# Order of the drain steps after the last batch tile in a software-pipelined, hand-synchronised embedding, two-layer interaction and MLP kernel

A Trainium2 kernel in raw Bass, reviewed for correctness before it was run.

## The reference

~~~python
import numpy as np
import jax
import jax.numpy as jnp
def _softmax(x, axis=-1):
    return jax.nn.softmax(x, axis=axis)
def _gelu(x):
    return jax.nn.gelu(x, approximate=True)
def _silu(x):
    return jax.nn.silu(x)
def _sigmoid(x):
    return jax.nn.sigmoid(x)
def _layernorm(x, axis=-1, eps=1e-05):
    m = jnp.mean(x, axis=axis, keepdims=True)
    v = jnp.var(x, axis=axis, keepdims=True)
    return (x - m) / jnp.sqrt(v + eps)
def _scatter_add(tgt, idx, src, axis=0):
    return tgt.at[idx].add(src)
def _segment_sum(src, seg, n):
    return jax.ops.segment_sum(src, seg, n)
kernel_name = 'mk_dlrm_tower_d1_rec_r8_6d6032'
def setup_inputs(seed: int=0):
    np.random.seed(seed)
    _w = jnp.asarray
    def _rec_inputs():
        import jax
        import jax.numpy as jnp
        _tk = jax.random.key(seed)
        dense_ctx = jax.random.normal(jax.random.fold_in(_tk, 190), (1024, 16), jnp.float32)
        ids = jnp.stack([jax.random.randint(jax.random.fold_in(_tk, 200 + f), (1024,), 0, v, jnp.int32) for f, v in enumerate([12500, 12500, 125000, 125000, 12500, 1000, 12500, 1000, 125000, 1000, 125000, 12500, 12500, 12500, 125000, 1250, 125000, 1000, 1250, 12500, 125000, 1250, 1250, 125000, 125000, 125000, 1250, 125000, 1000, 1250, 1250, 12500, 125000, 1250, 1250, 12500, 1250, 125000, 1000])], axis=1)
        tbl_0 = 0.05 * jax.random.normal(jax.random.fold_in(_tk, 500 + 0), (12500, 16), jnp.float32)
        tbl_1 = 0.05 * jax.random.normal(jax.random.fold_in(_tk, 500 + 1), (12500, 16), jnp.float32)
        tbl_2 = 0.05 * jax.random.normal(jax.random.fold_in(_tk, 500 + 2), (125000, 16), jnp.float32)
        tbl_3 = 0.05 * jax.random.normal(jax.random.fold_in(_tk, 500 + 3), (125000, 16), jnp.float32)
        tbl_4 = 0.05 * jax.random.normal(jax.random.fold_in(_tk, 500 + 4), (12500, 16), jnp.float32)
        tbl_5 = 0.05 * jax.random.normal(jax.random.fold_in(_tk, 500 + 5), (1000, 16), jnp.float32)
        tbl_6 = 0.05 * jax.random.normal(jax.random.fold_in(_tk, 500 + 6), (12500, 16), jnp.float32)
        tbl_7 = 0.05 * jax.random.normal(jax.random.fold_in(_tk, 500 + 7), (1000, 16), jnp.float32)
        tbl_8 = 0.05 * jax.random.normal(jax.random.fold_in(_tk, 500 + 8), (125000, 16), jnp.float32)
        tbl_9 = 0.05 * jax.random.normal(jax.random.fold_in(_tk, 500 + 9), (1000, 16), jnp.float32)
        tbl_10 = 0.05 * jax.random.normal(jax.random.fold_in(_tk, 500 + 10), (125000, 16), jnp.float32)
        tbl_11 = 0.05 * jax.random.normal(jax.random.fold_in(_tk, 500 + 11), (12500, 16), jnp.float32)
        tbl_12 = 0.05 * jax.random.normal(jax.random.fold_in(_tk, 500 + 12), (12500, 16), jnp.float32)
        tbl_13 = 0.05 * jax.random.normal(jax.random.fold_in(_tk, 500 + 13), (12500, 16), jnp.float32)
        tbl_14 = 0.05 * jax.random.normal(jax.random.fold_in(_tk, 500 + 14), (125000, 16), jnp.float32)
        tbl_15 = 0.05 * jax.random.normal(jax.random.fold_in(_tk, 500 + 15), (1250, 16), jnp.float32)
        tbl_16 = 0.05 * jax.random.normal(jax.random.fold_in(_tk, 500 + 16), (125000, 16), jnp.float32)
        tbl_17 = 0.05 * jax.random.normal(jax.random.fold_in(_tk, 500 + 17), (1000, 16), jnp.float32)
        tbl_18 = 0.05 * jax.random.normal(jax.random.fold_in(_tk, 500 + 18), (1250, 16), jnp.float32)
        tbl_19 = 0.05 * jax.random.normal(jax.random.fold_in(_tk, 500 + 19), (12500, 16), jnp.float32)
        tbl_20 = 0.05 * jax.random.normal(jax.random.fold_in(_tk, 500 + 20), (125000, 16), jnp.float32)
        tbl_21 = 0.05 * jax.random.normal(jax.random.fold_in(_tk, 500 + 21), (1250, 16), jnp.float32)
        tbl_22 = 0.05 * jax.random.normal(jax.random.fold_in(_tk, 500 + 22), (1250, 16), jnp.float32)
        tbl_23 = 0.05 * jax.random.normal(jax.random.fold_in(_tk, 500 + 23), (125000, 16), jnp.float32)
        tbl_24 = 0.05 * jax.random.normal(jax.random.fold_in(_tk, 500 + 24), (125000, 16), jnp.float32)
        tbl_25 = 0.05 * jax.random.normal(jax.random.fold_in(_tk, 500 + 25), (125000, 16), jnp.float32)
        tbl_26 = 0.05 * jax.random.normal(jax.random.fold_in(_tk, 500 + 26), (1250, 16), jnp.float32)
        tbl_27 = 0.05 * jax.random.normal(jax.random.fold_in(_tk, 500 + 27), (125000, 16), jnp.float32)
        tbl_28 = 0.05 * jax.random.normal(jax.random.fold_in(_tk, 500 + 28), (1000, 16), jnp.float32)
        tbl_29 = 0.05 * jax.random.normal(jax.random.fold_in(_tk, 500 + 29), (1250, 16), jnp.float32)
        tbl_30 = 0.05 * jax.random.normal(jax.random.fold_in(_tk, 500 + 30), (1250, 16), jnp.float32)
        tbl_31 = 0.05 * jax.random.normal(jax.random.fold_in(_tk, 500 + 31), (12500, 16), jnp.float32)
        tbl_32 = 0.05 * jax.random.normal(jax.random.fold_in(_tk, 500 + 32), (125000, 16), jnp.float32)
        tbl_33 = 0.05 * jax.random.normal(jax.random.fold_in(_tk, 500 + 33), (1250, 16), jnp.float32)
        tbl_34 = 0.05 * jax.random.normal(jax.random.fold_in(_tk, 500 + 34), (1250, 16), jnp.float32)
        tbl_35 = 0.05 * jax.random.normal(jax.random.fold_in(_tk, 500 + 35), (12500, 16), jnp.float32)
        tbl_36 = 0.05 * jax.random.normal(jax.random.fold_in(_tk, 500 + 36), (1250, 16), jnp.float32)
        tbl_37 = 0.05 * jax.random.normal(jax.random.fold_in(_tk, 500 + 37), (125000, 16), jnp.float32)
        tbl_38 = 0.05 * jax.random.normal(jax.random.fold_in(_tk, 500 + 38), (1000, 16), jnp.float32)
        _rk = jax.random.fold_in(_tk, 7)
        W_top1 = 0.0606339 * jax.random.normal(jax.random.fold_in(_tk, 801), (272, 512), jnp.float32)
        W_top2 = 0.0441942 * jax.random.normal(jax.random.fold_in(_tk, 802), (512, 256), jnp.float32)
        W_top3 = 0.0625 * jax.random.normal(jax.random.fold_in(_tk, 803), (256, 1), jnp.float32)
        b_top1 = jnp.zeros((512,), jnp.float32)
        b_top2 = jnp.zeros((256,), jnp.float32)
        return (dense_ctx, ids, tbl_0, tbl_1, tbl_2, tbl_3, tbl_4, tbl_5, tbl_6, tbl_7, tbl_8, tbl_9, tbl_10, tbl_11, tbl_12, tbl_13, tbl_14, tbl_15, tbl_16, tbl_17, tbl_18, tbl_19, tbl_20, tbl_21, tbl_22, tbl_23, tbl_24, tbl_25, tbl_26, tbl_27, tbl_28, tbl_29, tbl_30, tbl_31, tbl_32, tbl_33, tbl_34, tbl_35, tbl_36, tbl_37, tbl_38, W_top1, b_top1, W_top2, b_top2, W_top3)
    dense_ctx, ids, tbl_0, tbl_1, tbl_2, tbl_3, tbl_4, tbl_5, tbl_6, tbl_7, tbl_8, tbl_9, tbl_10, tbl_11, tbl_12, tbl_13, tbl_14, tbl_15, tbl_16, tbl_17, tbl_18, tbl_19, tbl_20, tbl_21, tbl_22, tbl_23, tbl_24, tbl_25, tbl_26, tbl_27, tbl_28, tbl_29, tbl_30, tbl_31, tbl_32, tbl_33, tbl_34, tbl_35, tbl_36, tbl_37, tbl_38, W_top1, b_top1, W_top2, b_top2, W_top3 = _rec_inputs()
    def _L0_rec_setup():
        import jax, jax.numpy as jnp
        import numpy as np
        B, F0, D = (256, 39, 16)
        H1, H2 = (128, 128)
        key = jax.random.key(seed)
        k1, k2, k3 = jax.random.split(key, 3)
        x = jax.random.normal(k1, (B, F0, D), dtype=jnp.float32)
        def xavier(k, out_c, in_c):
            bound = np.sqrt(6.0 / (in_c + out_c)).astype(np.float32)
            return jax.random.uniform(k, (out_c, in_c, 1), dtype=jnp.float32, minval=-bound, maxval=bound)
        W0 = xavier(k2, H1, F0 * F0)
        W1 = xavier(k3, H2, F0 * H1)
        return {'input': x, 'W0': W0, 'W1': W1}
    _L0_rec_all = _L0_rec_setup()
    _L0_rec_in = {k: v for k, v in _L0_rec_all.items() if k in ('W0', 'W1')}
    del _L0_rec_all
    return {'dense_ctx': dense_ctx, 'ids': ids, 'tbl_0': tbl_0, 'tbl_1': tbl_1, 'tbl_2': tbl_2, 'tbl_3': tbl_3, 'tbl_4': tbl_4, 'tbl_5': tbl_5, 'tbl_6': tbl_6, 'tbl_7': tbl_7, 'tbl_8': tbl_8, 'tbl_9': tbl_9, 'tbl_10': tbl_10, 'tbl_11': tbl_11, 'tbl_12': tbl_12, 'tbl_13': tbl_13, 'tbl_14': tbl_14, 'tbl_15': tbl_15, 'tbl_16': tbl_16, 'tbl_17': tbl_17, 'tbl_18': tbl_18, 'tbl_19': tbl_19, 'tbl_20': tbl_20, 'tbl_21': tbl_21, 'tbl_22': tbl_22, 'tbl_23': tbl_23, 'tbl_24': tbl_24, 'tbl_25': tbl_25, 'tbl_26': tbl_26, 'tbl_27': tbl_27, 'tbl_28': tbl_28, 'tbl_29': tbl_29, 'tbl_30': tbl_30, 'tbl_31': tbl_31, 'tbl_32': tbl_32, 'tbl_33': tbl_33, 'tbl_34': tbl_34, 'tbl_35': tbl_35, 'tbl_36': tbl_36, 'tbl_37': tbl_37, 'tbl_38': tbl_38, 'W_top1': W_top1, 'b_top1': b_top1, 'W_top2': W_top2, 'b_top2': b_top2, 'W_top3': W_top3, 'L0_rec_W0': _L0_rec_in['W0'], 'L0_rec_W1': _L0_rec_in['W1']}
def reference(dense_ctx, ids, tbl_0, tbl_1, tbl_2, tbl_3, tbl_4, tbl_5, tbl_6, tbl_7, tbl_8, tbl_9, tbl_10, tbl_11, tbl_12, tbl_13, tbl_14, tbl_15, tbl_16, tbl_17, tbl_18, tbl_19, tbl_20, tbl_21, tbl_22, tbl_23, tbl_24, tbl_25, tbl_26, tbl_27, tbl_28, tbl_29, tbl_30, tbl_31, tbl_32, tbl_33, tbl_34, tbl_35, tbl_36, tbl_37, tbl_38, W_top1, b_top1, W_top2, b_top2, W_top3, L0_rec_W0, L0_rec_W1):
    import jax
    import jax.numpy as jnp
    def _L0_rec_ref(input, W0, W1):
        import jax, jax.numpy as jnp
        import numpy as np
        B, F0, D = (256, 39, 16)
        H1, H2 = (128, 128)
        x0 = input
        h = input
        outs = []
        for W in (W0, W1):
            Hout, P, _ = W.shape
            Hk = h.shape[1]
            Wr = W[:, :, 0].reshape(Hout, x0.shape[1], Hk)
            h = jnp.einsum('bfd,bqd,hfq->bhd', x0, h, Wr)
            outs.append(h)
        result = jnp.concatenate(outs, axis=1)
        return jnp.sum(result, axis=2)
    e = jnp.stack([tbl_0[ids[:, 0]], tbl_1[ids[:, 1]], tbl_2[ids[:, 2]], tbl_3[ids[:, 3]], tbl_4[ids[:, 4]], tbl_5[ids[:, 5]], tbl_6[ids[:, 6]], tbl_7[ids[:, 7]], tbl_8[ids[:, 8]], tbl_9[ids[:, 9]], tbl_10[ids[:, 10]], tbl_11[ids[:, 11]], tbl_12[ids[:, 12]], tbl_13[ids[:, 13]], tbl_14[ids[:, 14]], tbl_15[ids[:, 15]], tbl_16[ids[:, 16]], tbl_17[ids[:, 17]], tbl_18[ids[:, 18]], tbl_19[ids[:, 19]], tbl_20[ids[:, 20]], tbl_21[ids[:, 21]], tbl_22[ids[:, 22]], tbl_23[ids[:, 23]], tbl_24[ids[:, 24]], tbl_25[ids[:, 25]], tbl_26[ids[:, 26]], tbl_27[ids[:, 27]], tbl_28[ids[:, 28]], tbl_29[ids[:, 29]], tbl_30[ids[:, 30]], tbl_31[ids[:, 31]], tbl_32[ids[:, 32]], tbl_33[ids[:, 33]], tbl_34[ids[:, 34]], tbl_35[ids[:, 35]], tbl_36[ids[:, 36]], tbl_37[ids[:, 37]], tbl_38[ids[:, 38]]], axis=1)
    z = _L0_rec_ref(e, L0_rec_W0, L0_rec_W1)
    z = z.reshape(z.shape[0], -1)
    h = jnp.concatenate([z, dense_ctx], axis=1)
    h = jnp.maximum(h @ W_top1 + b_top1, 0.0)
    h = jnp.maximum(h @ W_top2 + b_top2, 0.0)
    y = h @ W_top3
    return y
_drawn_inputs = setup_inputs
def setup_inputs(seed=0):
    import zlib
    import numpy as np
    out = dict(_drawn_inputs(seed))
    spreads = {'b_top1': (0.0, 0.1), 'b_top2': (0.0, 0.1)}
    factors = {'tbl_0': 7.014,
     'tbl_1': 6.274,
     'tbl_2': 6.777,
     'tbl_3': 6.889,
     'tbl_4': 7.082,
     'tbl_5': 7.082,
     'tbl_6': 6.816,
     'tbl_7': 7.695,
     'tbl_8': 7.242,
     'tbl_9': 7.457,
     'tbl_10': 7.031,
     'tbl_11': 7.083,
     'tbl_12': 7.2,
     'tbl_13': 7.364,
     'tbl_14': 7.03,
     'tbl_15': 7.373,
     'tbl_16': 6.505,
     'tbl_17': 7.726,
     'tbl_18': 6.969,
     'tbl_19': 7.677,
     'tbl_20': 6.594,
     'tbl_21': 7.576,
     'tbl_22': 7.364,
     'tbl_23': 7.458,
     'tbl_24': 6.457,
     'tbl_25': 7.129,
     'tbl_26': 7.292,
     'tbl_27': 7.117,
     'tbl_28': 7.108,
     'tbl_29': 7.186,
     'tbl_30': 6.646,
     'tbl_31': 6.773,
     'tbl_32': 7.242,
     'tbl_33': 7.272,
     'tbl_34': 6.963,
     'tbl_35': 6.959,
     'tbl_36': 7.496,
     'tbl_37': 6.748,
     'tbl_38': 7.009,
     'L0_rec_W1': 8.0}
    for name, (base, spread) in spreads.items():
        noise = np.random.default_rng([zlib.crc32(name.encode()), seed]).standard_normal(out[name].shape)
        drawn = base * np.exp(spread * noise) if base else spread * noise
        out[name] = jnp.asarray(drawn.astype(out[name].dtype))
    for name, factor in factors.items():
        out[name] = (out[name] * factor).astype(out[name].dtype)
    return out
~~~

## The kernel before

This version deadlocked:

~~~text
DeadlockException: Deadlock detected!
simulate(): machine quiescent with 52 timeline(s) still parked — deadlock:
  core 0 I-2553: parked on SemWait { wait: SyncWait { sync_type: semaphore, id: 132, ant_name: Some("g_done"), wait_mode: sem_ge_imm, wait_value: Some(88), wait_reg: None }, receive_overhead_ns: 8 }
  core 0 I-2555: parked on DeviceAcquire { device: Engine { engine: Activation, component: WAIT_STAGE }, role: OTHER, parts: DeviceParts { mask: 65535, mode: 0 } }
  core 0 I-2557: parked on DeviceAcquire { device: Engine { engine: Activation, component: WAIT_STAGE }, role: OTHER, parts: DeviceParts { mask: 65535, mode: 0 } }
  core 0 I-2559: parked on DeviceAcquire { device: Engine { engine: Activation, component: WAIT_STAGE }, role: OTHER, parts: DeviceParts { mask: 65535, mode: 0 } }
  core 0 I-2561: parked on DeviceAcquire { device: Engine { engine: Activation, component: WAIT_STAGE }, role: OTHER, parts: DeviceParts { mask: 65535, mode: 0 } }
  core 0 I-2563: parked on DeviceAcquire { device: Engine { engine: Activation, component: WAIT_STAGE }, role: OTHER, parts: DeviceParts { mask: 65535, mode: 0 } }
  core 0 I-2565: parked on DeviceAcquire { device: Engine { engine: Activation, component: WAIT_STAGE }, role: OTHER, parts: DeviceParts { mask: 65535, mode: 0 } }
  core 0 I-2567: parked on DeviceAcquire { device: Engine { engine: Activation, component: WAIT_STAGE }, role: OTHER, parts: DeviceParts { mask: 65535, mode: 0 } }
[cut]
~~~

~~~python
from contextlib import ExitStack
import concourse.bass as bass
from concourse import mybir
F32 = mybir.dt.float32
F32R = mybir.dt.float32r
I32 = mybir.dt.int32
ALU = mybir.AluOpType
ACT = mybir.ActivationFunctionType
P = 128
SHIFTS = 3
LAG = 2
PROD_RING = 3
PART_RING = 2
SLOTS = 4
BATCHES = (6, 5, 5)
def build(nc, dense, ids, tables, w_top1, b_top1, w_top2, b_top2, w_top3, w0, w1, out):
    NB, NF = ids.shape
    D = tables[0].shape[1]
    H = w0.shape[0]
    ND = dense.shape[1]
    M1, M2 = w_top2.shape
    TILES = NB // P
    KR = SHIFTS * NF
    NSHIFT = NF // 2 + 1
    CHUNKS = -(-NSHIFT // SHIFTS)
    shifts = [min(SHIFTS, NSHIFT - SHIFTS * j) for j in range(CHUNKS)]
    rows = [n * NF for n in shifts]
    COL = 512
    SB = COL // D
    BLOCKS = P // SB
    HALF = 2 * COL
    NP = 2 * CHUNKS
    GROUPS = P // 8
    GF = NF + 1
    assert NF % 2 == 1 and D == 16 and H == P and TILES % 2 == 0 and TILES >= 6
    steps = [("m1", 0), ("XT", 0), ("XT", 1), ("L1", 0), ("L1", 1)]
    steps += [("HT", k) for k in range(4)] + [("L1", 2), ("L1", 3), ("m2", 0), ("L1", 4), ("L1", 5), ("m3", 0)]
    steps += [("G", i) for i in range(4)] + [("L1", 6), ("L1", 7)] + [("G", i) for i in range(4, 8)]
    steps += [("L1", 8), ("L1", 9)] + [("G", i) for i in range(8, 12)] + [("L1", 10), ("L1", 11)]
    steps += [("T", k) for k in range(4)] + [("L2", 0), ("L1", 12), ("L1", 13)]
    TILE_OF = {"T": 1, "XT": 0, "L1": 0, "HT": -1, "G": -1, "L2": -1, "m1": -2, "m2": -2, "m3": -2}
    PER = {"T": 4, "XT": 2, "HT": 4, "G": 12, "L2": 1, "m1": 1, "m2": 1}
    jobs = [s for s in steps if s[0] not in ("L1", "m3")]
    bank_of = {job: n % 4 for n, job in enumerate(jobs)}
    tail_steps = [("m1", -1)] + [("HT", k) for k in range(4)] + [("m2", -1)]
    tail_steps += [("G", i) for i in range(4)] + [("m3", -1)] + [("G", i) for i in range(4, 12)]
    tail_steps += [("L2", 0), ("m1", 0), ("m2", 0), ("m3", 0)]
    tail_bank, turn = {}, 0
    for name, i in tail_steps:
        tail_bank[name, i] = tail_bank["m2", i] if name == "m3" else turn % 4
        turn += name != "m3"
    def present(name, has1, has2, more):
        off = TILE_OF[name]
        return more if off == 1 else off == 0 or (has1 if off == -1 else has2)
    with ExitStack() as ctx:
        def sb(name, shape, dt=F32):
            return ctx.enter_context(nc.sbuf_tensor(name, shape, dt))
        def bank(name):
            return ctx.enter_context(nc.psum_tensor(name, [P, 512], F32))
        def sem(name):
            return ctx.enter_context(nc.semaphore(name))
        ident = sb("ident", [P, P])
        begun = sb("begun", [1, 1])
        part_no = sb("part_no", [P, 1], I32)
        odd_bit = sb("odd_bit", [P, 1], I32)
        mask = sb("mask", [P, 2])
        w0_rows = sb("w0_rows", [H, 2 * NF, NF])
        w0_pairs = sb("w0_pairs", [H, NSHIFT, NF])
        w0_hi = sb("w0_hi", [KR, CHUNKS, H], F32R)
        w0_lo = sb("w0_lo", [KR, CHUNKS, H], F32R)
        w1_t = sb("w1_t", [P, NF, H])
        wt1 = sb("wt1", [P, 2, M1])
        wt1_dense = sb("wt1_dense", [ND, M1])
        wt2 = sb("wt2", [P, M1 // P, M2])
        wt3 = sb("wt3", [P, M2 // P])
        bt1 = sb("bt1", [P, M1 // P])
        bt2 = sb("bt2", [P, M2 // P])
        dense_in = sb("dense_in", [P, TILES, ND])
        dense_t = sb("dense_t", [ND, NB])
        idx = [sb(f"idx{p}", [P, NF], I32) for p in range(2)]
        emb = [sb(f"emb{p}", [P, KR, D]) for p in range(2)]
        xa = [sb(f"xa{p}", [KR, P, D]) for p in range(2)]
        shifted = sb("shifted", [P, SLOTS, P * D])
        prod = sb("prod", [KR, PROD_RING, HALF])
        p_hi = sb("p_hi", [KR, PART_RING, HALF], F32R)
        p_lo = sb("p_lo", [KR, PART_RING, HALF], F32R)
        h1 = sb("h1", [H, P, D])
        h1_t = sb("h1_t", [P, GROUPS, H])
        xd = sb("xd", [P, GROUPS, 2, GF])
        g_sb = sb("g_sb", [H, GF, P])
        z2 = sb("z2", [H, P])
        m1 = sb("m1", [P, M1 // P, P])
        m2 = sb("m2", [P, M2 // P, P])
        y = sb("y", [1, NB])
        raw = shifted[:, :, :].rearrange("p s n -> p (s n)")
        w1_raw = raw[0:H, 0:NF * H].rearrange("h (f q) -> h f q", f=NF)
        w0_cols = raw[0:H, NF * H:NF * H + 2 * NF * NF].rearrange("h (f q) -> h f q", f=NF)
        b_h = [bank(f"b_h{i}") for i in range(BLOCKS)]
        b_r = [bank(f"b_r{i}") for i in range(4)]
        s_ids = [sem(f"ids_loaded{p}") for p in range(2)]
        s_gather = [sem(f"gathered{p}") for p in range(2)]
        s_begun = sem("gather_begun")
        s_w0 = sem("w0_loaded")
        s_w1 = sem("w1_loaded")
        s_dense = sem("dense_loaded")
        s_mlpw = sem("mlp_weights_loaded")
        s_zero = sem("pool_zeroed")
        s_const = sem("pool_consts")
        s_mask = sem("mask_ready")
        s_w0v = sem("w0_pairs_step")
        s_prep = sem("prep_transposed")
        s_prepped = sem("prep_copied")
        s_w0lo = sem("w0_lo_ready")
        s_emb3 = sem("emb_tripled")
        s_t = sem("emb_transposed")
        s_xa = sem("xa_ready")
        s_shift = [sem(f"shifted{k}") for k in range(SLOTS)]
        s_prod = sem("product_ready")
        s_hi = sem("hi_ready")
        s_lo = sem("lo_ready")
        s_l1 = sem("product_used")
        s_h1 = sem("h1_ready")
        s_ht = sem("h1_transposed")
        s_htc = sem("h1_t_ready")
        s_xt = sem("x_transposed")
        s_xd = sem("xd_ready")
        s_g = sem("g_done")
        s_gc = sem("g_ready")
        s_l2 = sem("layer2_done")
        s_z2 = sem("z2_ready")
        s_m1 = sem("mlp1_done")
        s_m1c = sem("m1_ready")
        s_m2 = sem("mlp2_done")
        s_m2c = sem("m2_ready")
        s_m3 = sem("mlp3_done")
        s_y = sem("y_ready")
        s_out = sem("out_stored")
        copied = {"T": s_xa, "XT": s_xd, "HT": s_htc, "G": s_gc, "L2": s_z2, "m1": s_m1c, "m2": s_y}
        block = ctx.enter_context(nc.Block())
        prep = [("w0", 0, 4), ("w0", 4, CHUNKS - 5), ("w0", CHUNKS - 1, 1), ("dense", 0, 4), ("dense", 4, 4)]
        prep += [("w1", f, min(4, NF - f)) for f in range(0, NF, 4)]
        W0_PREPS = 3
        def over_tiles(eng, tile, last):
            tile(0, 0, False, False, True)
            tile(1, 1, True, False, True)
            with eng.Fori(1, TILES // 2 - 1) as u:
                tile(2 * u, 0, True, True, True)
                tile(2 * u + 1, 1, True, True, True)
            tile(TILES - 2, 0, True, True, True)
            tile(TILES - 1, 1, True, True, False)
            last()
        def slot_uses(j):
            same = [i for i in range(CHUNKS) if i % SLOTS == j % SLOTS]
            return sum(shifts[i] for i in same), sum(shifts[i] for i in same if i <= j)
        @block.sync
        def _(sp):
            def load_ids(t, par):
                sp.dma_start(idx[par][:, :], ids[bass.ds(t * P, P), :]).then_inc(s_ids[par], 16)
            load_ids(0, 0)
            sp.dma_start(w0_rows[:, 0:NF, :], w0.rearrange("h (f q) o -> h f (q o)", f=NF)).then_inc(s_w0, 16)
            load_ids(1, 1)
            sp.dma_start(dense_in[:, :, :], dense.rearrange("(t p) n -> p t n", p=P)).then_inc(s_dense, 16)
            sp.dma_start(w1_raw, w1.rearrange("h (f q) o -> h f (q o)", f=NF)).then_inc(s_w1, 16)
            sp.dma_start(wt1[:, :, :], w_top1[0:2 * P, :].rearrange("(k p) n -> p k n", p=P)).then_inc(s_mlpw, 16)
            sp.dma_start(wt1_dense[:, :], w_top1[2 * P:2 * P + ND, :]).then_inc(s_mlpw, 16)
            sp.dma_start(wt2[:, :, :], w_top2.rearrange("(k p) n -> p k n", p=P)).then_inc(s_mlpw, 16)
            with nc.allow_non_contiguous_dma(reason="biases and the last layer, 1024 numbers, one per partition"):
                sp.dma_start(bt1[:, :], b_top1.rearrange("(k p) -> p k", p=P)).then_inc(s_mlpw, 16)
                sp.dma_start(bt2[:, :], b_top2.rearrange("(k p) -> p k", p=P)).then_inc(s_mlpw, 16)
                sp.dma_start(wt3[:, :], w_top3.rearrange("(k p) n -> p (k n)", p=P)).then_inc(s_mlpw, 16)
            def tile(t, par, has1, has2, more):
                sp.wait_ge(s_xa, 4 * t + 4)
                if more and not (isinstance(t, int) and t >= TILES - 2):
                    sp.wait_ge(s_gather[par], (t - par) * (8 * NF) + 16 * NF)
                    load_ids(t + 2, par)
                for j in range(CHUNKS):
                    if has1 or j >= SLOTS:
                        last = 2 * (j - SLOTS) + 2 if j >= SLOTS else 2 * (j + (CHUNKS - 1 - j) // SLOTS * SLOTS) + 2 - NP
                        sp.wait_ge(s_prod, NP * t + last)
                    for s in range(shifts[j]):
                        k = SHIFTS * j + s
                        sp.dma_start(shifted[NF * s:NF * (s + 1), j % SLOTS, :],
                                     xa[par][k:k + NF, :, :].rearrange("f b d -> f (b d)")).then_inc(s_shift[j % SLOTS], 16)
            over_tiles(sp, tile, lambda: None)
            sp.wait_ge(s_y, TILES)
            sp.dma_start(out.rearrange("n o -> o n"), y[:, :]).then_inc(s_out, 16)
            sp.wait_ge(s_out, 16)
        @block.gpsimd
        def _(pool):
            pool.memset(ident[:, :], 0.0).then_inc(s_zero, 1)
            pool.iota(part_no[:, :], pattern=[[0, 1]], base=0, channel_multiplier=1).then_inc(s_const, 1)
            pool.wait_ge(s_zero, 1)
            pool.affine_select(out=ident[:, :], in_=ident[:, :], compare_op=ALU.not_equal, fill=1.0, base=0,
                               pattern=[[-1, P]], channel_multiplier=1).then_inc(s_const, 1)
            pool.wait_ge(s_const, 2)
            def gather(t, par, has1, has2, more):
                if has2:
                    pool.wait_ge(s_t, 4 * t - 4)
                if has1:
                    pool.wait_ge(s_begun, t)
                pool.wait_ge(s_ids[par], (t - par) * 8 + 16)
                pool.tensor_tensor(begun[:, :], ident[0:1, 0:1], ident[0:1, 0:1], ALU.add).then_inc(s_begun, 1)
                for f in range(NF):
                    pool.indirect_dma_start(emb[par][:, f, :], None, tables[f],
                                            bass.IndirectOffsetOnAxis(ap=idx[par][:, f:f + 1], axis=0)
                                            ).then_inc(s_gather[par], 16)
            over_tiles(pool, gather, lambda: None)
        @block.vector
        def _(dve):
            dve.wait_ge(s_const, 1)
            dve.tensor_single_scalar(odd_bit[:, :], part_no[:, :], D, op=ALU.bitwise_and).then_inc(s_mask, 1)
            dve.wait_ge(s_mask, 1)
            dve.tensor_single_scalar(mask[:, 0:1], odd_bit[:, :], 0, op=ALU.is_equal).then_inc(s_mask, 1)
            dve.tensor_single_scalar(mask[:, 1:2], odd_bit[:, :], D, op=ALU.is_equal).then_inc(s_mask, 1)
            dve.wait_ge(s_mask, 3)
            for c in range(2):
                dve.tensor_copy(xd[:, :, c, NF], mask[:, c:c + 1].broadcast_to([P, GROUPS])).then_inc(s_mask, 1)
            dve.wait_ge(s_w0, 16)
            dve.tensor_copy(w0_cols[:, :, 0:NF], w0_rows[:, 0:NF, :]).then_inc(s_w0v, 1)
            dve.tensor_copy(w0_cols[:, :, NF:2 * NF], w0_rows[:, 0:NF, :]).then_inc(s_w0v, 1)
            dve.tensor_copy(w0_rows[:, NF:2 * NF, :], w0_rows[:, 0:NF, :]).then_inc(s_w0v, 1)
            dve.wait_ge(s_w0v, 3)
            fc = w0_cols.rearrange("h f q -> h (f q)")
            fr = w0_rows[:, :, :].rearrange("h f q -> h (f q)")
            dve.tensor_copy(w0_pairs[:, 0, :], fc[:, 0:(2 * NF + 1) * (NF - 1) + 1:2 * NF + 1]).then_inc(s_w0v, 1)
            for k in range(1, NSHIFT):
                a = fc[:, k:k + (2 * NF + 1) * (NF - 1) + 1:2 * NF + 1]
                b = fr[:, NF * k:NF * k + (NF + 1) * (NF - 1) + 1:NF + 1]
                dve.tensor_tensor(w0_pairs[:, k, :], a, b, ALU.add).then_inc(s_w0v, 1)
            for i in range(W0_PREPS):
                _, a, n = prep[i]
                dve.wait_ge(s_prepped, i + 1)
                dve.tensor_tensor(w0_lo[0:rows[a], a:a + n, :], b_r[i][0:rows[a], 0:n * P].rearrange("p (j h) -> p j h", h=P),
                                  w0_hi[0:rows[a], a:a + n, :].bitcast(F32), ALU.subtract).then_inc(s_w0lo, 1)
            def multiply(t, par, n, has1):
                j, half = n // 2, n % 2
                if half == 0:
                    if j == 0:
                        dve.wait_ge(s_xa, 4 * t + 4)
                    total, upto = slot_uses(j)
                    dve.wait_ge(s_shift[j % SLOTS], 16 * total * t + 16 * upto)
                last = n - PROD_RING if n >= PROD_RING else n + (NP - 1 - n) // PROD_RING * PROD_RING - NP
                if has1 or last >= 0:
                    dve.wait_ge(s_lo, NP * t + last + 1)
                K, cols = rows[j], slice(half * HALF, (half + 1) * HALF)
                dve.tensor_tensor(prod[0:K, n % PROD_RING, :], xa[par][0:K, :, :].rearrange("k b d -> k (b d)")[:, cols],
                                  shifted[0:K, j % SLOTS, cols], ALU.mult).then_inc(s_prod, 1)
            def lo_part(t, n, has1):
                dve.wait_ge(s_hi, NP * t + n + 1)
                if has1 or n >= PART_RING:
                    dve.wait_ge(s_l1, NP * t + n - PART_RING + 1)
                K = rows[n // 2]
                dve.tensor_tensor(p_lo[0:K, n % PART_RING, :], prod[0:K, n % PROD_RING, :],
                                  p_hi[0:K, n % PART_RING, :].bitcast(F32), ALU.subtract).then_inc(s_lo, 1)
            def tile(t, par, has1, has2, more):
                for n in range(NP + LAG):
                    if n < NP:
                        multiply(t, par, n, has1)
                    if n >= LAG:
                        lo_part(t, n - LAG, has1)
            over_tiles(dve, tile, lambda: None)
        @block.scalar
        def _(act):
            for k, (kind, a, n) in enumerate(prep):
                act.wait_ge(s_prep, k + 1)
                src = b_r[k % 4][:, 0:n * P]
                if kind == "w0":
                    act.activation(w0_hi[0:rows[a], a:a + n, :], src[0:rows[a], :].rearrange("p (j h) -> p j h", h=P),
                                   ACT.Copy).then_inc(s_prepped, 1)
                elif kind == "dense":
                    act.activation(dense_t[:, a * P:(a + n) * P], src[0:ND, :], ACT.Copy).then_inc(s_prepped, 1)
                else:
                    act.activation(w1_t[:, a:a + n, :], src.rearrange("p (j h) -> p j h", h=P),
                                   ACT.Copy).then_inc(s_prepped, 1)
            act.wait_ge(s_mlpw, 96)
            act.wait_ge(s_mask, 3)
            def triple(t, par):
                act.wait_ge(s_gather[par], (t - par) * (8 * NF) + 16 * NF)
                act.activation(emb[par][:, NF:KR, :].rearrange("p (s f) d -> p s (f d)", s=SHIFTS - 1),
                               emb[par][:, 0:NF, :].rearrange("p f d -> p (f d)").unsqueeze(1).broadcast_to([P, SHIFTS - 1, NF * D]),
                               ACT.Copy).then_inc(s_emb3, 1)
            def copy_xa(t, par, k, has):
                act.wait_ge(s_t, 4 * t + k + 1)
                if has and k == 0:
                    act.wait_ge(s_prod, NP * (t - 1))
                src = b_r[bank_of["T", k]][0:KR, :].rearrange("p (d b) -> p d b", b=P)
                act.activation(xa[par][:, :, 4 * k:4 * k + 4].rearrange("p b d -> p d b"), src, ACT.Copy).then_inc(s_xa, 1)
            def hi_part(t, n, has1):
                act.wait_ge(s_prod, NP * t + n + 1)
                if has1 or n >= PART_RING:
                    act.wait_ge(s_l1, NP * t + n - PART_RING + 1)
                K = rows[n // 2]
                act.activation(p_hi[0:K, n % PART_RING, :], prod[0:K, n % PROD_RING, :], ACT.Copy).then_inc(s_hi, 1)
            def copy_h1(t):
                for c in range(BLOCKS):
                    act.wait_ge(s_l1, NP * t + NP - 1 + c // 2)
                    act.activation(h1[:, c * SB:(c + 1) * SB, :], b_h[c][:, :].rearrange("p (b d) -> p b d", d=D),
                                   ACT.Copy).then_inc(s_h1, 1)
            def copy_h1_t(t, k, b):
                act.wait_ge(s_ht, 4 * t + k + 1)
                act.activation(h1_t[:, 4 * k:4 * k + 4, :], b_r[b][:, :].rearrange("p (g h) -> p g h", h=H),
                               ACT.Copy).then_inc(s_htc, 1)
            def spread_x(t, k, b):
                act.wait_ge(s_xt, 2 * t + k + 1)
                src = b_r[b][:, 0:8 * NF].rearrange("p (g f) -> p g f", f=NF)
                for c in range(2):
                    i = act.activation(xd[:, 8 * k:8 * k + 8, c, 0:NF], src, ACT.Copy, scale=mask[:, c:c + 1])
                i.then_inc(s_xd, 1)
            def copy_g(t, i, b):
                batch, s = divmod(i, 4)
                g0, n = sum(BATCHES[:batch]), BATCHES[batch]
                act.wait_ge(s_g, 12 * t + i + 1)
                dst = g_sb[:, :, :].rearrange("q f (g s c) -> q g s c f", s=4, c=2)[:, g0:g0 + n, s]
                src = b_r[b][:, 0:n * 2 * GF].rearrange("q (g c f) -> q g c f", c=2, f=GF)
                act.activation(dst, src, ACT.Copy).then_inc(s_gc, 1)
            def mlp1_out(t, b):
                act.wait_ge(s_m1, t + 1)
                for k in range(M1 // P):
                    i = act.activation(m1[:, k, :], b_r[b][:, k * P:(k + 1) * P], ACT.Relu, bias=bt1[:, k:k + 1])
                i.then_inc(s_m1c, 1)
            def mlp2_out(t, b):
                act.wait_ge(s_m2, t + 1)
                for k in range(M2 // P):
                    i = act.activation(m2[:, k, :], b_r[b][:, k * P:(k + 1) * P], ACT.Relu, bias=bt2[:, k:k + 1])
                i.then_inc(s_m2c, 1)
            def mlp3_out(t, b):
                act.wait_ge(s_m3, t + 1)
                act.activation(y[:, bass.ds(t * P, P)], b_r[b][0:1, 0:P], ACT.Copy).then_inc(s_y, 1)
            def copy_z2(t, b):
                act.wait_ge(s_l2, t + 1)
                act.activation(z2[:, :], b_r[b][:, 0:P], ACT.Copy).then_inc(s_z2, 1)
            def copy_out(name, i, t, par, b, has):
                if name == "T":
                    copy_xa(t, par, i, has)
                elif name == "XT":
                    spread_x(t, i, b)
                elif name == "HT":
                    copy_h1_t(t, i, b)
                elif name == "G":
                    copy_g(t, i, b)
                elif name == "L2":
                    copy_z2(t, b)
                elif name == "m1":
                    mlp1_out(t, b)
                elif name == "m2":
                    mlp2_out(t, b)
                else:
                    mlp3_out(t, b)
            def tile(t, par, has1, has2, more):
                done = -1
                parts = 0
                for name, i in steps:
                    if name == "L1":
                        done = i
                        continue
                    while parts < min(done + 1 + PART_RING, NP):
                        hi_part(t, parts, has1)
                        parts += 1
                    if not present(name, has1, has2, more):
                        continue
                    if name == "T" and i == 0:
                        triple(t + 1, 1 - par)
                    b = bank_of["m2" if name == "m3" else name, i]
                    copy_out(name, i, t + TILE_OF[name], par ^ (TILE_OF[name] & 1), b, has1)
                assert parts == NP
                copy_h1(t)
            def tail():
                for name, i in tail_steps:
                    t = TILES - 1 + (i if name[0] == "m" else 0)
                    copy_out(name, i, t, 1, tail_bank[name, i], True)
            triple(0, 0)
            for k in range(4):
                copy_xa(0, 0, k, False)
            over_tiles(act, tile, tail)
        @block.tensor
        def _(pe):
            pe.wait_ge(s_const, 2)
            for k, (kind, a, n) in enumerate(prep):
                if k >= 4:
                    pe.wait_ge(s_prepped, k - 3)
                    if k - 4 < W0_PREPS:
                        pe.wait_ge(s_w0lo, k - 3)
                if kind == "w0":
                    pe.wait_ge(s_w0v, 3 + NSHIFT)
                if kind == "dense":
                    pe.wait_ge(s_dense, 16)
                if kind == "w1":
                    pe.wait_ge(s_w1, 16)
                for i in range(n):
                    dst = b_r[k % 4][:, i * P:(i + 1) * P]
                    if kind == "w0":
                        r = rows[a + i]
                        m = pe.transpose(dst[0:r, :], w0_pairs[:, :, :].rearrange("h k f -> h (k f)")[:, (a + i) * KR:(a + i) * KR + r], ident[:, :])
                    elif kind == "dense":
                        m = pe.transpose(dst[0:ND, :], dense_in[:, a + i, :], ident[:, :])
                    else:
                        m = pe.transpose(dst, w1_raw[:, a + i, :], ident[:, :])
                m.then_inc(s_prep, 1)
            pe.wait_ge(s_prepped, len(prep))
            pe.wait_ge(s_mlpw, 96)
            pe.wait_ge(s_mask, 5)
            def transpose_emb(t, par, k, b):
                if k == 0:
                    pe.wait_ge(s_emb3, t + 1)
                for i in range(4):
                    m = pe.transpose(b_r[b][0:KR, i * P:(i + 1) * P], emb[par][:, :, 4 * k + i], ident[:, :])
                m.then_inc(s_t, 1)
            def transpose_x(t, par, k, b):
                pe.wait_ge(s_xa, 4 * t + 4)
                for i in range(8):
                    g = 8 * k + i
                    src = xa[par][0:NF, 8 * g:8 * g + 8, :].rearrange("f b d -> f (b d)")
                    m = pe.matmul(b_r[b][:, i * NF:(i + 1) * NF], src, ident[0:NF, 0:NF], start=True, stop=True)
                m.then_inc(s_xt, 1)
            def transpose_h1(t, k, b):
                pe.wait_ge(s_h1, BLOCKS * t + k + 1)
                for i in range(4):
                    g = 4 * k + i
                    src = h1[:, 8 * g:8 * g + 8, :].rearrange("q b d -> q (b d)")
                    m = pe.transpose(b_r[b][:, i * P:(i + 1) * P], src, ident[:, :])
                m.then_inc(s_ht, 1)
            def layer1(t, n, has1):
                j, half = n // 2, n % 2
                if j == 0 and has1:
                    pe.wait_ge(s_h1, BLOCKS * t - BLOCKS + 2 * half + 2)
                pe.wait_ge(s_lo, NP * t + n + 1)
                K = rows[j]
                passes = [(w0_hi, p_hi), (w0_hi, p_lo), (w0_lo, p_hi)]
                for i, (w, p) in enumerate(passes):
                    for c in range(2):
                        m = pe.matmul(b_h[2 * half + c][:, :], w[0:K, j, :], p[0:K, n % PART_RING, c * COL:(c + 1) * COL],
                                      start=(j == 0 and i == 0), stop=(j == CHUNKS - 1 and i == 2))
                m.then_inc(s_l1, 1)
            def contract_d(t, i, b):
                batch, s = divmod(i, 4)
                if i == 0:
                    pe.wait_ge(s_htc, 4 * t + 4)
                    pe.wait_ge(s_xd, 2 * t + 2)
                g0 = sum(BATCHES[:batch])
                r = slice(32 * s, 32 * s + 32)
                for g in range(BATCHES[batch]):
                    m = pe.matmul(b_r[b][:, g * 2 * GF:(g + 1) * 2 * GF], h1_t[r, g0 + g, :],
                                  xd[r, g0 + g, :, :].rearrange("p c f -> p (c f)"), start=True, stop=True)
                m.then_inc(s_g, 1)
            def layer2(t, b):
                pe.wait_ge(s_gc, 12 * t + 12)
                for f in range(NF):
                    m = pe.matmul(b_r[b][:, 0:P], w1_t[:, f, :], g_sb[:, f, :], start=(f == 0), stop=(f == NF - 1))
                m.then_inc(s_l2, 1)
            def mlp1(t, b):
                pe.wait_ge(s_z2, t + 1)
                for k in range(M1 // P):
                    o, cols = b_r[b][:, k * P:(k + 1) * P], slice(k * P, (k + 1) * P)
                    pe.matmul(o, wt1[:, 0, cols], g_sb[:, NF, :], start=True, stop=False)
                    pe.matmul(o, wt1[:, 1, cols], z2[:, :], start=False, stop=False)
                    m = pe.matmul(o, wt1_dense[:, cols], dense_t[:, bass.ds(t * P, P)], start=False, stop=True)
                m.then_inc(s_m1, 1)
            def mlp2(t, b):
                pe.wait_ge(s_m1c, t + 1)
                for k in range(M2 // P):
                    for i in range(M1 // P):
                        m = pe.matmul(b_r[b][:, k * P:(k + 1) * P], wt2[:, i, k * P:(k + 1) * P], m1[:, i, :],
                                      start=(i == 0), stop=(i == M1 // P - 1))
                m.then_inc(s_m2, 1)
            def mlp3(t, b):
                pe.wait_ge(s_m2c, t + 1)
                for i in range(M2 // P):
                    m = pe.matmul(b_r[b][0:1, 0:P], wt3[:, i:i + 1], m2[:, i, :], start=(i == 0), stop=(i == M2 // P - 1))
                m.then_inc(s_m3, 1)
            def run(name, i, t, par, b):
                if name == "T":
                    transpose_emb(t, par, i, b)
                elif name == "XT":
                    transpose_x(t, par, i, b)
                elif name == "HT":
                    transpose_h1(t, i, b)
                elif name == "G":
                    contract_d(t, i, b)
                elif name == "L2":
                    layer2(t, b)
                elif name == "m1":
                    mlp1(t, b)
                elif name == "m2":
                    mlp2(t, b)
                else:
                    mlp3(t, b)
            def wait_free(n, t, has1, has2, more):
                for m in range(n - 4, -1, -4):
                    if present(jobs[m][0], has1, has2, more):
                        name, i = jobs[m]
                        pe.wait_ge(copied[name], PER[name] * (t + TILE_OF[name]) + i + 1)
                        return
                for m in range(len(jobs) - 4 + (n - len(jobs)) % 4, -1, -4):
                    if has1 and present(jobs[m][0], has2, False, True):
                        name, i = jobs[m]
                        pe.wait_ge(copied[name], PER[name] * (t - 1 + TILE_OF[name]) + i + 1)
                        return
            def tile(t, par, has1, has2, more):
                for name, i in steps:
                    if name == "L1":
                        layer1(t, i, has1)
                        continue
                    if not present(name, has1, has2, more):
                        continue
                    if name != "m3":
                        wait_free(jobs.index((name, i)), t, has1, has2, more)
                    b = bank_of["m2" if name == "m3" else name, i]
                    run(name, i, t + TILE_OF[name], par ^ (TILE_OF[name] & 1), b)
            def tail():
                last = {bank_of[job]: job for job in jobs if job[0] != "T"}
                users = {b: (copied[n], PER[n] * (TILES - 1 + TILE_OF[n]) + i + 1) for b, (n, i) in last.items()}
                for name, i in tail_steps:
                    t, b = TILES - 1 + (i if name[0] == "m" else 0), tail_bank[name, i]
                    if name != "m3":
                        pe.wait_ge(*users[b])
                        users[b] = (copied[name], PER[name] * t + (0 if name[0] == "m" else i) + 1)
                    run(name, i, t, 1, b)
            for k in range(4):
                transpose_emb(0, 0, k, bank_of["T", k])
            over_tiles(pe, tile, tail)
TABLES = [f"tbl_{f}" for f in range(39)]
_INS = ["dense_ctx", "ids"] + TABLES + ["W_top1", "b_top1", "W_top2", "b_top2", "W_top3", "L0_rec_W0", "L0_rec_W1"]
def kernel(**inputs):
    import numpy as _np
    import concourse.bacc as _bacc
    from concourse import mybir as _mybir
    from concourse.bass_utils import run_bass_kernel_spmd as _run
    nc = _bacc.Bacc("TRN2", target_bir_lowering=False, num_devices=1)
    arrays, a = {}, {}
    for name in _INS:
        x = _np.ascontiguousarray(inputs[name])
        arrays[f"in_{name}"] = x
        a[name] = nc.dram_tensor(f"in_{name}", x.shape, _mybir.dt.from_np(x.dtype), kind="ExternalInput").ap()
    n = inputs["ids"].shape[0]
    out = nc.dram_tensor("out_y", (n, 1), _mybir.dt.float32, kind="ExternalOutput").ap()
    build(nc, a["dense_ctx"], a["ids"], [a[t] for t in TABLES], a["W_top1"], a["b_top1"], a["W_top2"], a["b_top2"],
          a["W_top3"], a["L0_rec_W0"], a["L0_rec_W1"], out)
    r = _run(nc, [arrays], core_ids=[0])
    return r.results[0]["out_y"]
~~~

## The change

The kernel processes 1024 rows as eight tiles of 128. It gathers 39 embeddings per row, forms layer 1 from symmetric shifted products in split float32r, contracts layer 1 with the embeddings for layer 2, and finishes with a three-layer MLP. Stages of neighbouring tiles are interleaved on the engines and share four rotating PSUM banks. The edit moves the last MLP layer of tile 6 ahead of the third contraction job in the drain sequence. The bank that MLP tile holds is then released before its next user asks for it.

~~~diff
--- before.py
+++ after.py
@@ -42,9 +42,9 @@
     PER = {"T": 4, "XT": 2, "HT": 4, "G": 12, "L2": 1, "m1": 1, "m2": 1}
     jobs = [s for s in steps if s[0] not in ("L1", "m3")]
     bank_of = {job: n % 4 for n, job in enumerate(jobs)}
     tail_steps = [("m1", -1)] + [("HT", k) for k in range(4)] + [("m2", -1)]
-    tail_steps += [("G", i) for i in range(4)] + [("m3", -1)] + [("G", i) for i in range(4, 12)]
+    tail_steps += [("G", 0), ("G", 1), ("m3", -1)] + [("G", i) for i in range(2, 12)]
     tail_steps += [("L2", 0), ("m1", 0), ("m2", 0), ("m3", 0)]
     tail_bank, turn = {}, 0
     for name, i in tail_steps:
         tail_bank[name, i] = tail_bank["m2", i] if name == "m3" else turn % 4
~~~

## The check

The check is the build for the chip, then a run in the instruction-level simulator with its race detector on. The run must end, and the outputs must be finite and agree with the reference within bounds. The ways it can end:

A. it passes
B. a data race: two accesses to the same memory (SBUF, PSUM or DRAM) that nothing orders, a PSUM bank conflict among them
C. a semaphore race: a wait that different increments can meet, or an increment or clear that is not ordered with a wait and can change what the wait sees
D. deadlock or hang: instructions wait on each other for ever, whether the build finds the cycle, the simulator stops, or the run times out
E. NaN or inf turns up in an output or on the way
F. wrong values: finite, but they differ from the reference by more than the check allows
G. a read of memory that was never written or still holds another tile's data, or an access out of bounds
H. the build refuses the kernel: no space, an operand or instruction that the hardware rules do not allow, or a check of the builder such as low-precision accumulation
I. the chip stops the program with an error

## The review, before the run

**Drain deadlock (the edited line).** The old wait `g_done >= 88` is 12·7+3+1, which is G3 of tile 7. G3 shared bank 1 with m2/m3 of tile 6, and m3 came after it.

The new bank order is m1:0, HT0–3:1,2,3,0, m2:1, G0:2, G1:3, m3:1, G2:0, G3:1, G4–G11:2,3,0,1,2,3,0,1, L2:2, m1:3, m2/m3:0. The PE waits come out as follows:
- m1(6) needs z2≥7, and HT0–2 need gc≥82, 83, 84. ACT supplies all of these inside tile 7.
- HT3 needs m1c≥7, m2(6) needs htc≥29, and G0/G1 need htc≥32.
- m3(6) needs m2c≥7, which ACT gives before its G0 copy.
- G2 needs htc≥32. G3 needs y≥7, and m3 now precedes it on both engines.
- G4–G11 need gc 85–92. L2 needs 96, m1(7) needs z2≥8, m2(7) needs m1c≥8, and m3(7) needs m2c≥8.
- SP needs `s_y` at 8, which is eight increments.

No cycle remains.

**PSUM banks.** `wait_free` and `users` always name the copy that last emptied the bank. m3 writes bank 1 only after `s_m2c`, so m2 has been read. T is absent in tile 7, and L2 falls back to G8. Safe.

**Rings.**
- `prod` (3 deep) is guarded by `s_lo`; previous-tile indices 12, 13 and 11 match slots 0, 1 and 2.
- `p_hi`/`p_lo` (2 deep) are guarded by `s_l1`, and 14 is even.
- `shifted` slots wait on `s_prod` before refill. `s_shift` waits count every DMA of the slot.
- `xa`, `emb` and `idx` have parity buffers with correct waits.

**Single buffers.**
- `g_sb`: `copy_g` of tile t-1 follows `mlp1_out` of t-2, so its last reader is done. Safe.
- `h1_t`: overwritten after `copy_g` has seen all twelve G jobs. Safe.
- `z2`, `m1`, `m2`: ordered through PE program order. Safe.
- `h1`: rewritten after all four HT copies. Safe.

**`xd` deserves the least trust.** It is allocated once, `xd = sb("xd", [P, GROUPS, 2, GF])`, with no parity. `TILE_OF` gives XT offset 0 and G offset -1, and the step list places XT0/XT1 before HT and G.

In trip t, ACT runs `spread_x(t)` and fills all 16 groups with the embeddings of tile t. Only afterwards does it copy HT of t-1. PE then runs `contract_d(t-1)`, which multiplies `h1_t` of tile t-1 by `xd[r, g0 + g, :, :]`, now holding tile t.

Take trip 1. `spread_x(1)` raises `s_xd` to 4. G of tile 0 asks only for `pe.wait_ge(s_xd, 2 * t + 2)`, which is 2, and for `s_htc >= 4`. ACT posts that fourth `s_htc` after `spread_x(1)`, so the overwrite is always complete.

The accesses are therefore ordered, and no race should be reported. The embeddings simply belong to the wrong rows. The Trainium skill's TensorE page lists ScalarE as a strict FIFO, which supports that ordering.

Tiles 0–6 get a wrong z2. Tile 7 is right, because its G jobs run in the drain with no further XT. Column NF of `xd` holds only the mask, so the layer 1 sums stay right.

With W1 scaled by 8, z2 has a spread near 2.6 against about 0.66 for the layer 1 sums. Seven eighths of the outputs should be far off.

**Other checks.** The pair weights, tripled rows, 32-row slices with even/odd mask, `g_sb` layout and W_top1 split match the reference. `raw` uses 8034 of 8192 words, and SP overwrites it only after prep. Each G job needs at most 480 of 512 columns. No read of unwritten memory was found. The split float32r passes keep layer 1 accurate.

Chances: A 4%, B 3%, C 1%, D 2%, E 1%, F 87%, G 1%, H 0.5%, I 0.5%.

Forecast: F

## The result

The version gave wrong values.

~~~text
output 0 (1024, 1): relative error 1.329e+00 (under 2e-2 is asked for); farthest at (301, 0): 2.2828755378723145 for -1.8033818006515503
~~~

## The repair

A later version passed the same check. Against the failing version:

~~~diff
--- before.py
+++ after.py
@@ -86,7 +86,7 @@
         p_lo = sb("p_lo", [KR, PART_RING, HALF], F32R)
         h1 = sb("h1", [H, P, D])
         h1_t = sb("h1_t", [P, GROUPS, H])
-        xd = sb("xd", [P, GROUPS, 2, GF])
+        xd = [sb(f"xd{p}", [P, GROUPS, 2, GF]) for p in range(2)]
         g_sb = sb("g_sb", [H, GF, P])
         z2 = sb("z2", [H, P])
         m1 = sb("m1", [P, M1 // P, P])
@@ -214,7 +214,8 @@
             dve.tensor_single_scalar(mask[:, 1:2], odd_bit[:, :], D, op=ALU.is_equal).then_inc(s_mask, 1)
             dve.wait_ge(s_mask, 3)
             for c in range(2):
-                dve.tensor_copy(xd[:, :, c, NF], mask[:, c:c + 1].broadcast_to([P, GROUPS])).then_inc(s_mask, 1)
+                for p in range(2):
+                    dve.tensor_copy(xd[p][:, :, c, NF], mask[:, c:c + 1].broadcast_to([P, GROUPS])).then_inc(s_mask, 1)
             dve.wait_ge(s_w0, 16)
             dve.tensor_copy(w0_cols[:, :, 0:NF], w0_rows[:, 0:NF, :]).then_inc(s_w0v, 1)
             dve.tensor_copy(w0_cols[:, :, NF:2 * NF], w0_rows[:, 0:NF, :]).then_inc(s_w0v, 1)
@@ -300,11 +301,11 @@
                 act.wait_ge(s_ht, 4 * t + k + 1)
                 act.activation(h1_t[:, 4 * k:4 * k + 4, :], b_r[b][:, :].rearrange("p (g h) -> p g h", h=H),
                                ACT.Copy).then_inc(s_htc, 1)
-            def spread_x(t, k, b):
+            def spread_x(t, par, k, b):
                 act.wait_ge(s_xt, 2 * t + k + 1)
                 src = b_r[b][:, 0:8 * NF].rearrange("p (g f) -> p g f", f=NF)
                 for c in range(2):
-                    i = act.activation(xd[:, 8 * k:8 * k + 8, c, 0:NF], src, ACT.Copy, scale=mask[:, c:c + 1])
+                    i = act.activation(xd[par][:, 8 * k:8 * k + 8, c, 0:NF], src, ACT.Copy, scale=mask[:, c:c + 1])
                 i.then_inc(s_xd, 1)
             def copy_g(t, i, b):
                 batch, s = divmod(i, 4)
@@ -333,7 +334,7 @@
                 if name == "T":
                     copy_xa(t, par, i, has)
                 elif name == "XT":
-                    spread_x(t, i, b)
+                    spread_x(t, par, i, b)
                 elif name == "HT":
                     copy_h1_t(t, i, b)
                 elif name == "G":
@@ -398,7 +399,7 @@
                 m.then_inc(s_prep, 1)
             pe.wait_ge(s_prepped, len(prep))
             pe.wait_ge(s_mlpw, 96)
-            pe.wait_ge(s_mask, 5)
+            pe.wait_ge(s_mask, 7)
             def transpose_emb(t, par, k, b):
                 if k == 0:
                     pe.wait_ge(s_emb3, t + 1)
@@ -431,7 +432,7 @@
                         m = pe.matmul(b_h[2 * half + c][:, :], w[0:K, j, :], p[0:K, n % PART_RING, c * COL:(c + 1) * COL],
                                       start=(j == 0 and i == 0), stop=(j == CHUNKS - 1 and i == 2))
                 m.then_inc(s_l1, 1)
-            def contract_d(t, i, b):
+            def contract_d(t, par, i, b):
                 batch, s = divmod(i, 4)
                 if i == 0:
                     pe.wait_ge(s_htc, 4 * t + 4)
@@ -440,7 +441,7 @@
                 r = slice(32 * s, 32 * s + 32)
                 for g in range(BATCHES[batch]):
                     m = pe.matmul(b_r[b][:, g * 2 * GF:(g + 1) * 2 * GF], h1_t[r, g0 + g, :],
-                                  xd[r, g0 + g, :, :].rearrange("p c f -> p (c f)"), start=True, stop=True)
+                                  xd[par][r, g0 + g, :, :].rearrange("p c f -> p (c f)"), start=True, stop=True)
                 m.then_inc(s_g, 1)
             def layer2(t, b):
                 pe.wait_ge(s_gc, 12 * t + 12)
@@ -475,7 +476,7 @@
                 elif name == "HT":
                     transpose_h1(t, i, b)
                 elif name == "G":
-                    contract_d(t, i, b)
+                    contract_d(t, par, i, b)
                 elif name == "L2":
                     layer2(t, b)
                 elif name == "m1":
~~~

## Which parts matter

Each of these was run through the same check:

- only the part of the repair at lines 217 to 303 (from `dve.tensor_copy(xd[:, :, c, NF], mask[:, c:c + 1].broadcast_to([P, GRO`) of the failing version: was refused by the build ("IndexError: too many indices for AP: access pattern is 3-dimensional, but 4 were indexed /   line 537, in kernel: build(nc, a["dense_ctx"], a["ids"], [a[t] for t in TABLES], a["W_top1"], a["b_top1"], a["W_top2"], a["b_top2"], /   line 208, in build: @block.vector")
- the repair without its part at lines 89 to 89 (from `xd = sb("xd", [P, GROUPS, 2, GF])`) of the failing version: was refused by the build ("IndexError: too many indices for AP: access pattern is 3-dimensional, but 4 were indexed /   line 537, in kernel: build(nc, a["dense_ctx"], a["ids"], [a[t] for t in TABLES], a["W_top1"], a["b_top1"], a["W_top2"], a["b_top2"], /   line 208, in build: @block.vector")

## Why

**The fault.** `xd = sb("xd", [P, GROUPS, 2, GF])` is one buffer, while two tiles need it within one trip. In `steps`, `("XT", 0), ("XT", 1)` stand before the `HT` and `G` entries. `TILE_OF` gives `XT` offset 0 and `HT` and `G` offset -1. So a trip for tile t fills `xd` with the embeddings of tile t, and only later contracts `h1_t` of tile t-1 against it.

**Trip by trip.** In `tile(0, 0, False, False, True)` `G` is absent, because `has1` is False. `spread_x` writes tile 0 into `xd` and brings `s_xd` to 2.

In `tile(1, 1, True, False, True)` ScalarE runs both `spread_x` steps of tile 1 before any `copy_h1_t`. They overwrite all 16 groups, and `s_xd` becomes 4. Only then does ScalarE post the `copy_h1_t` increments of tile 0.

TensorE reaches `contract_d` for tile 0 later in that trip. Its waits are `pe.wait_ge(s_htc, 4 * t + 4)`, which is 4, and `pe.wait_ge(s_xd, 2 * t + 2)`, which is 2. The fourth `s_htc` comes after the overwrite in ScalarE's code. The read therefore always sees tile 1. The `s_xd` wait is a lower bound that the next tile has already passed.

**Which rows.** Every later trip repeats this, so tiles 0 to 6 use the next tile's embeddings. Tile 7 is right, since its `G` steps run in `tail_steps`, which hold no `XT`. The tool's farthest row, 301, is 2·128+45 and lies in tile 2. Column `NF` of `xd` holds only the mask, which does not depend on the tile, so the layer 1 sums stay right and `z2` is wrong.

**Why no race is reported.** The overwrite comes before the read through `s_htc`. The following overwrite comes after the read, because `spread_x` waits on `s_xt`, raised by a later TensorE step. All accesses are ordered; only the order is wrong.

**The edit under review.** It did its own job, since this run ended. In the earlier drain `("G", 3)` and `m2` of tile 6 shared bank 1, and `m3` stood after `G3` on both engines. TensorE waited before `G3` for the `s_y` increment of tile 6, which that later `m3` feeds. ScalarE waited at `G3` for `g_done` 88, which is 12·7+3+1. The `xd` lines are the same in both versions, so the wrong order was already present; the deadlock kept outputs from being compared.

**The repair.** `xd` becomes a list of two buffers, and `spread_x` and `contract_d` index it by `par`. The existing `par ^ (TILE_OF[name] & 1)` gives `G` the parity of tile t-1, and the drain passes 1, the parity of tile 7. A buffer is now refilled by `XT` of tile t+2, which TensorE issues after `G` of tile t. This is a cure, because each tile keeps its own data until it has been used.

The extra `dve.tensor_copy` fills the mask column of the second buffer. Two more fills raise the last `s_mask` count from 5 to 7, so TensorE's wait follows. The other lines pass `par` through. None is unrelated.

**What the runs of parts show.** Both were refused by the build with an `IndexError`, because the indexed form and the single declaration do not fit together. They show that the indexed uses need the list declaration; the list without the indexed uses was not run. They do not separate the `s_mask` wait or the second mask fill from the rest; leaving out either one alone was not run.

**Not settled.** The tool gives one total error and one row. That exactly seven tiles are wrong follows from the code, not from the output.

## On a chip

Yes, wrong outputs should come out on a chip too, with no error raised; this was not run there. The overwrite precedes the read by code order and the `s_htc` wait, and the TensorE page of the Trainium skill says that ScalarE's queue is strict FIFO and that matmuls complete in program order.

## The review in hindsight

The forecast and the cause were both right. The deciding step was to set the position of `XT` and `G` in `steps` against `TILE_OF` for a buffer "allocated once", and then to count trip 1: `s_xd` already 4 where "G of tile 0 asks only for" 2.

The second decisive step was asking what `s_htc >= 4` implies. Because ScalarE posts it after the overwrite, the review could rule out a race between that overwrite and the read, and choose wrong values over B. It did not state the other half, that the next overwrite follows the read through `s_xt`.

It also did not stop at the edited line. It went through the drain banks, found no cycle left, and the run did end.

One small weakness: "z2 has a spread near 2.6 against about 0.66" is stated without its arithmetic, and no run shows it. The forecast did not need it. "Seven eighths of the outputs should be far off" agrees with the code, but the tool names only one row.

## What to carry to other kernels

In a software pipeline, list for each buffer which tile its writer and its reader handle in the same trip, and which runs first under the code order and the waits. If the writer for tile t runs before the reader for tile t-1, one copy is not enough, even when every access is ordered and the race detector is silent. A `wait_ge` on a running count proves that a tile was written, not that it has not since been replaced. When a deadlock is removed, check the whole data path again, because the hung run never had its values compared.
